# A change to a kernel

A Trainium2 kernel in Tile for eight cores. Each change is traced through the code before it is run; then its result is given, and at the end why.

## The inputs

From the reference program:

~~~python
kernel_name = 'mk_macaron_d2_jaxref_r8_441be5'
~~~

The reference program's inputs, by name, type and shape, before any split over the cores:

~~~text
L0_attn_x: bfloat16 [8, 512, 128]
L0_attn_qkv_weight: bfloat16 [384, 128]
L0_attn_qkv_weight_mask: bfloat16 [384, 128]
L0_attn_out_weight: bfloat16 [128, 128]
L0_attn_out_weight_mask: bfloat16 [128, 128]
L0_attn_out_bias: bfloat16 [128]
L0_attn_out_bias_mask: bfloat16 [128]
L0_ffn_W_base: bfloat16 [128, 128]
L0_ffn_b_base: bfloat16 [128]
L0_ffn_Wd1: bfloat16 [8, 128, 32]
L0_ffn_bd1: bfloat16 [8, 32]
L0_ffn_Wd2: bfloat16 [8, 32, 128]
L0_ffn_bd2: bfloat16 [8, 128]
L0_ffn_Wa_down: bfloat16 [8, 128, 64]
L0_ffn_ba_down: bfloat16 [8, 64]
L0_ffn_Wa_up: bfloat16 [8, 64, 128]
L0_ffn_ba_up: bfloat16 [8, 128]
L1_attn_conv_kernel: bfloat16 [3, 1, 128]
L1_attn_A_log: bfloat16 [128, 16]
L1_attn_W_bc: bfloat16 [128, 32]
L1_attn_b_bc: bfloat16 [32]
L1_attn_Dcoeff: bfloat16 [128]
L1_attn_W_dt: bfloat16 [128, 64]
L1_attn_b_dt: bfloat16 [64]
L1_attn_W_dtp: bfloat16 [64, 128]
L1_attn_b_dtp: bfloat16 [128]
L1_ffn_gate_w: bfloat16 [128, 8]
L1_ffn_bias: bfloat16 [8]
L1_ffn_up_w: bfloat16 [8, 128, 512]
L1_ffn_up_b: bfloat16 [8, 512]
L1_ffn_down_w: bfloat16 [8, 512, 128]
L1_ffn_down_b: bfloat16 [8, 128]
L1_ffn_sw_up: bfloat16 [128, 512]
L1_ffn_sb_up: bfloat16 [512]
L1_ffn_sw_down: bfloat16 [512, 128]
L1_ffn_sb_down: bfloat16 [128]
~~~

## The kernel

This version passes the check below. Parts that the changes do not touch are left out, as marked.

~~~python
from contextlib import ExitStack
import numpy as np
import ml_dtypes
import concourse.bass as bass
from concourse import mybir
F32 = mybir.dt.float32
BF = mybir.dt.bfloat16
I32 = mybir.dt.int32
U32 = mybir.dt.uint32
A = mybir.AluOpType
AF = mybir.ActivationFunctionType
X = mybir.AxisListType.X
# ... lines 13 to 37 left out
def kernel(tc, ins, outs):
    nc = tc.nc
    V, S, G, T, SY = nc.vector, nc.scalar, nc.gpsimd, nc.tensor, nc.sync
# ... lines 41 to 45 left out
    with (
        tc.sbuf_pool(name="cp", bufs=1) as cp,
        tc.sbuf_pool(name="wp", bufs=2) as wp,
        tc.sbuf_pool(name="w1", bufs=1) as w1,
        ExitStack() as outer,
    ):
        P = {}
        def psum(stack, tag, nbig, nacc, nsmall):
            P["big"] = stack.enter_context(tc.psum_pool(name="pb" + tag, bufs=nbig))
            P["acc"] = stack.enter_context(tc.psum_pool(name="pa" + tag, bufs=nacc))
            P["small"] = stack.enter_context(tc.psum_pool(name="ps" + tag, bufs=nsmall))
        def big(dt=F32):
            return P["big"].tile([128, 1024], dt, name="big")
        def accum(shape=(128, 512), dt=F32):
            return P["acc"].tile(list(shape), dt, name="accum")
        def small(shape=(128, 512), dt=F32):
            return P["small"].tile(list(shape), dt, name="small")
# ... lines 63 to 100 left out
        hb = cp.tile([128, 128], BF, name="hb")
        SY.dma_start(out=hb[:], in_=ins[L0F + "b_base"][:].partition_broadcast(128))
# ... lines 103 to 150 left out
        onesf = cp.tile([128, 1], F32, name="onesf")
        V.memset(onesf[:], 1.0)
# ... lines 153 to 155 left out
        xa = [cp.tile([128, 2, 128], F32, name=f"xa{h}") for h in range(2)]
        xc = [cp.tile([128, 2, 128], F32, name=f"xc{h}") for h in range(2)]
        def vecprep(vr, name):
            pv = small((128, 32), BF)
# ... lines 160 to 166 left out
        Ghi = cp.tile([128, 2, 128], BF, name="Ghi")
        Glo = cp.tile([128, 2, 128], BF, name="Glo")
        cbl = cp.tile([128, 2], F32, name="cbl")
        b2 = cp.tile([128, 8], F32, name="b2")
        sq = cp.tile([128, 8], F32, name="sq")
        nlen = cp.tile([128, 1], F32, name="nlen")
        V.memset(nlen[:], -512.0)
# ... lines 174 to 182 stand in the diff
            pw = small((128, 256), BF)
            for g in range(2):
                T.transpose(pw[:, g * 128:(g + 1) * 128], Wd2[:, g, :], ident)
            pwv = pw[:].rearrange("p (g c) -> p g c", g=2)
            V.tensor_copy(out=W2T[:], in_=pwv)
            V.tensor_scalar(out=W2n[:], in0=W2T[:], scalar1=-2.0, scalar2=None, op0=A.mult)
            return None
        def prep_gg():
            pg = big()
            for g in range(2):
                T.matmul(pg[:, g * 128:(g + 1) * 128], lhsT=W2T[:, g, :], rhs=W2T[:, g, :], start=(g == 0), stop=(g == 1), skip_group_check=True)
            return pg
# ... lines 195 to 201 stand in the diff
            for g in range(2):
                T.matmul(pb[:, g * 4:g * 4 + 4], lhsT=W2T[:, g, :], rhs=bb[:, 4 * g:4 * g + 4], start=(g == 0), stop=(g == 1), skip_group_check=True)
            V.tensor_scalar(out=b2[:], in0=P["bd2c"], scalar1=2.0, scalar2=None, op0=A.mult)
            V.tensor_tensor(out=sq[:], in0=P["bd2c"], in1=P["bd2c"], op=A.mult)
            V.scalar_tensor_tensor(out=cbm[:], in0=pb[:].rearrange("p (g c) -> p g c", g=2), scalar=2.0,
                                   in1=esum.unsqueeze(1).to_broadcast([128, 2, 4]), op0=A.mult, op1=A.mult)
# ... lines 208 to 210 left out
        def prep_bt():
            pw = big(BF)
            for c in range(4):
                T.transpose(pw[:, c * 128:(c + 1) * 128], gwt[:, c, :], ident)
            S.copy(out=WT[:].rearrange("p c o -> p (c o)"), in_=pw[:, 0:512])
        def prep_b():
            for c in range(4):
                V.scalar_tensor_tensor(out=gwt[:, c, :], in0=wqm[:, c, :], scalar=0.0, in1=wq[:, c, :], op0=A.is_gt, op1=A.mult)
            V.scalar_tensor_tensor(out=ob[:, 0, :], in0=ob[:, 1, :], scalar=0.0, in1=ob[:, 0, :], op0=A.is_gt, op1=A.mult)
# ... lines 220 to 226 left out
        def prep_c():
            G.memset(wpad[:], 0.0)
            G.memset(wpad[:, :, 8:9], 1.0)
            V.tensor_tensor(out=gw[:], in0=gw[:], in1=gwr[:], op=A.subtract)
            V.tensor_copy(out=gw[0:1, :], in_=gb[:])
        def prep_up(es):
            for e in es:
                V.tensor_tensor(out=upw[:, e, :], in0=upw[:, e, :], in1=r0[:, e, :], op=A.subtract)
                G.tensor_copy(out=upw[0:1, e, :], in_=r0[0:1, e, :])
# ... lines 236 to 246 left out
        def prep_rep():
            bbc = P["bbc"]
            prp = small((128, 2))
# ... lines 250 to 252 left out
        def prep_dt():
            pw2 = small((128, 128), BF)
# ... lines 255 to 258 left out
        def prep_wc():
            wdtT, bdt, vb = P["wdtT"], P["bdt"], P["vb"]
            pw3 = small((128, 132))
# ... lines 262 to 264 left out
            V.tensor_tensor(out=bc[:], in0=vb[:, 3:4], in1=pw3[:, 128:129], op=A.add)
        def prep_sel():
            G.tensor_copy(out=wrep[:], in_=wbc[:].rearrange("p (a n) -> p a n", a=2).unsqueeze(3).to_broadcast([128, 2, 16, 8]))
# ... lines 268 to 270 left out
            for g in range(16):
                G.tensor_tensor(out=asel[:, g, :, :], in0=esel[:, g, :].rearrange("p (n d) -> p n d", d=8),
                                in1=nega[:].unsqueeze(2).to_broadcast([128, 16, 8]), op=A.mult)
        H = (slice(0, 256), slice(256, 512))
        ACTE, PEE, DVEE = mybir.EngineType.Activation, mybir.EngineType.PE, mybir.EngineType.DVE
        xn1 = [cp.tile([128, 2, 128], BF, name=f"xn1{h}") for h in range(2)]
        for t_ in xn1:
            G.memset(t_[:, :, 0:1], 1.0)
        def layernorm(src, one=None, act=False, between=None):
            mv, rs = ln_stats(src, act)
            if between is not None:
                between()
            return ln_apply(src, mv, rs, one)
        def ln_stats(src, act=False):
            st = wp.tile([128, 2, 6], F32, name="st")
            mv = wp.tile([128, 2, 2], F32, name="mv")
            ve = wp.tile([128, 2], F32, name="ve")
            rs = wp.tile([128, 2], F32, name="rs")
            for t in range(2):
                V.bn_stats(out=st[:, t, :], in_=src[:, t, :])
            for t in range(2):
                V.bn_aggr(out=mv[:, t, :], in_=st[:, t, :])
            if act:
                S.activation(out=ve[:], in_=mv[:, :, 1], func=AF.Ln, bias=epsc[:])
                S.activation(out=rs[:], in_=ve[:], func=AF.Exp, scale=-0.5)
            else:
                G.tensor_scalar(out=ve[:], in0=mv[:, :, 1], scalar1=EPS, scalar2=None, op0=A.add)
                G.tensor_tensor(out=rs[:], in0=ve[:], in1=nhalf[:, 0:2], op=A.pow)
            return mv, rs
        def ln_apply(src, mv, rs, one=None):
            xn = wp.tile([128, 2, 128], BF, name="xn") if one is None else xn1[one]
            lo = 0 if one is None else 1
            for t in range(2):
                V.tensor_scalar(out=xn[:, t, lo:128], in0=src[:, t, lo:128], scalar1=mv[:, t, 0:1], scalar2=rs[:, t:t + 1],
                                op0=A.subtract, op1=A.mult)
            return xn
        def xpose(xn, wide=False):
            p = big(BF) if wide else small((128, 256), BF)
            for t in range(2):
                T.transpose(p[:, t * 128:(t + 1) * 128], xn[:, t, :], ident)
            return p[:, 0:256]
        def bias_add(x, b):
            G.tensor_tensor(out=x[:], in0=x[:], in1=b.unsqueeze(1).to_broadcast([128, 2, 128]), op=A.add)
        class L0:
# ... lines 315 to 320 left out
            def norm(self, h, lnsrc=None, act=True):
                xn = layernorm(self.x[h] if lnsrc is None else lnsrc, act=act)
                bias_add(self.x[h], hb[:])
                return xn
            def hidden(self, h, xn, wide=True):
                xT = self.xT[h]
                p = xpose(xn, wide)
                V.tensor_scalar(out=xT[:], in0=p, scalar1=1.0, scalar2=0.0, op0=A.mult, op1=A.add, accum_out=self.sx[h][:])
            def hidden_mm(self, h, act=True, wide=True):
                if act == 2:
                    p = big()
                    ph = [p[:, 0:256], p[:, 512:768]]
                else:
                    ph = [big()[:, 0:256] if wide else small((128, 256))[:] for g in range(2)]
                for g in range(2):
                    if g == 0 or wide:
                        T.matmul(ph[g], lhsT=Wd1[:, 4 * g:4 * g + 4, :].rearrange("p e h -> p (e h)"), rhs=self.xT[h][:], start=True, stop=True)
                for g in range(2):
                    if g == 1 and not wide:
                        T.matmul(ph[g], lhsT=Wd1[:, 4 * g:4 * g + 4, :].rearrange("p e h -> p (e h)"), rhs=self.xT[h][:], start=True, stop=True)
                    if act == 2 or (act and g == 0):
                        S.activation(out=self.hT[h][g][:], in_=ph[g], func=AF.Relu, bias=P["bd1c"][:, g:g + 1])
                    else:
# ... lines 344 to 350 stand in the diff
                T.matmul(pr[:, sl], lhsT=W2n[:, g, :], rhs=xT[:], start=True, stop=False)
                T.matmul(pr[:, sl], lhsT=Ghi[:, g, :], rhs=hT[:], start=False, stop=False)
                T.matmul(pr[:, sl], lhsT=Glo[:, g, :], rhs=hT[:], start=False, stop=True)
                junk = wp.tile([128, 256], BF, name="junk")
                V.scalar_tensor_tensor(out=junk[:], in0=pr[:, sl], scalar=cbl[:, g:g + 1], in1=hT[:], op0=A.add, op1=A.mult,
                                       accum_out=self.ls[h][:, g:g + 1])
            def front(self, h, lnsrc=None, act=True):
                xn = self.norm(h, lnsrc, act)
# ... lines 359 to 365 stand in the diff
                    T.matmul(pl[:], lhsT=self.sx[h][:], rhs=b2[:], start=False, stop=False, skip_group_check=True)
                    for g in range(2):
                        T.matmul(pl[:, 4 * g:4 * g + 4], lhsT=self.ls[h][:, g:g + 1], rhs=nesum, start=False, stop=(h == 1 and g == 1), skip_group_check=True)
                mx = wp.tile([1, 8], F32, name="mx")
                ix = wp.tile([1, 8], U32, name="ix")
                V.max_with_indices(out_max=mx[:], out_indices=ix[:], in_=pl[:])
                wauf = Wau[:].rearrange("p e o -> p (e o)")
                wadf = Wad[:].rearrange("p e r -> p (e r)")
                pos = []
                for h in range(2):
                    po = big()
                    for t in range(2):
                        sl = slice(t * 128, (t + 1) * 128)
                        T.matmul(po[:, sl], lhsT=self.xT[h][:, sl], rhs=Wbase[:], start=(t == 0), stop=False, skip_group_check=True)
                    pos.append(po)
                wait()
                idx = nc.values_load(ix[0:1, 0:1], engines=[PEE, ACTE], min_val=0, max_val=7, skip_runtime_bounds_check_because="max_index over eight values is in 0..7")
# ... lines 383 to 389 stand in the diff
                    for t in range(2):
                        sl = slice(t * 128, (t + 1) * 128)
                        T.matmul(pos[h][:, sl], lhsT=aT[0:65, h * 256 + t * 128:h * 256 + t * 128 + 128], rhs=wauf[0:65, bass.ds(idx * 128, 128)],
                                 start=False, stop=(t == 1), skip_group_check=True)
                late()
                for h in range(2):
                    for t in range(2):
                        V.scalar_tensor_tensor(out=self.dst[h][:, t, :], in0=pos[h][:, t * 128:(t + 1) * 128], scalar=0.5, in1=self.x[h][:, t, :],
                                               op0=A.mult, op1=A.add)
                    after(h)
# ... lines 400 to 402 left out
        G.memset(kz[:], 0.0)
        va = cp.tile([128, 4, 16, 9], BF, name="va")
        ot = cp.tile([128, 4, 128], BF, name="ot")
        okc = cp.tile([128, 2], F32, name="okc")
# ... lines 407 to 415 left out
        def at_xT(h, xn, wide):
            bias_add(xa[h], ob[:, 0, :])
            p = xpose(xn, wide)
            xT = wp.tile([128, 256], BF, name="axT")
            V.tensor_copy(out=xT[:], in_=p)
            return xT
        def at_exp(hooks):
            steps = [(ih, jp, m, gp) for ih in range(2) for jp in range(2) for m in range(4) for gp in range(2)]
            n = len(steps) // 2
            def qk(i):
                ih, jp, m, gp = steps[i]
                pst = big()
# ... lines 428 to 435 left out
            for i, (ih, jp, m, gp) in enumerate(steps):
                if i % n == 0:
                    po = accum((128, 2, 144))
                pe = wp.tile([128, 2, 2, 256], BF, name="pe", bufs=3)
                S.activation(out=pe[:].rearrange("p u j i -> p (u j i)"), in_=psts[i][:], func=AF.Exp, scale=SCALE)
                if i + 3 < len(steps):
                    psts.append(qk(i + 3))
# ... lines 443 to 453 left out
        def at_norm(k, po):
            pv4 = po[:].rearrange("p b (h c) -> p b h c", c=9)
            den = pv4[:, :, :, 8]
            rc = wp.tile([128, 2, 16], F32, name="rc")
# ... lines 458 to 461 left out
            ge = wp.tile([128, 2, 16], F32, name="ge")
            V.tensor_scalar(out=ge[:], in0=den, scalar1=DEN_LO, scalar2=None, op0=A.is_ge)
            ok = wp.tile([128, 2, 16], F32, name="ok")
            V.scalar_tensor_tensor(out=ok[:], in0=den, scalar=DEN_HI, in1=ge[:], op0=A.is_le, op1=A.mult, accum_out=okc[:, k:k + 1])
        def at_flip(k, wide=True):
            p = xpose(ot[:, 2 * k:2 * k + 2, :], wide)
            oT = wp.tile([128, 256], BF, name="oT")
            V.tensor_copy(out=oT[:], in_=p)
            return oT
        def at_proj(k, oT):
            pp = small((128, 256))
            for t in range(2):
                sl = slice(t * 128, (t + 1) * 128)
                T.matmul(pp[:, sl], lhsT=oT[:, sl], rhs=WT[:, 3, :], start=True, stop=True)
            for t in range(2):
                V.tensor_tensor(out=xc[k][:, t, :], in0=pp[:, t * 128:(t + 1) * 128], in1=xa[k][:, t, :], op=A.add)
        def at_true_max():
            qa = w1.tile([128, 512], BF, name="qa")
            V.tensor_tensor(out=qa[:], in0=qm[:, 0, :], in1=qm[:, 1, :], op=A.add)
            V.tensor_tensor(out=qa[:], in0=qa[:], in1=qm[:, 2, :], op=A.add)
            V.tensor_tensor(out=qa[:], in0=qa[:], in1=qm[:, 3, :], op=A.add)
            with tc.For_i(0, 16) as h:
                qz = w1.tile([128, 512], BF, name="qz")
                V.tensor_scalar(out=qz[:], in0=qa[:], scalar1=hmask[:, bass.ds(h, 1)], scalar2=None, op0=A.mult)
                for ib in range(4):
                    s2 = big()
                    T.matmul(s2[:, 0:512], lhsT=qz[:, ib * 128:(ib + 1) * 128], rhs=kT[:], start=True, stop=True)
                    nm = wp.tile([128, 1], F32, name="nm")
                    V.reduce_max(out=nm[:], in_=s2[:, 0:512], axis=X)
                    V.tensor_scalar(out=nm[:], in0=nm[:], scalar1=-SCALE, scalar2=None, op0=A.mult)
                    p2 = wp.tile([128, 512], BF, name="p2")
                    dn = wp.tile([128, 1], F32, name="dn")
                    S.activation(out=p2[:], in_=s2[:, 0:512], func=AF.Exp, bias=nm[:], scale=SCALE, accum_out=dn[:])
                    pt = small((128, 512), BF)
                    for jb in range(4):
                        T.transpose(pt[:, jb * 128:(jb + 1) * 128], p2[:, jb * 128:(jb + 1) * 128], ident)
                    p2t = wp.tile([128, 512], BF, name="p2t")
                    V.tensor_copy(out=p2t[:], in_=pt[:])
                    o2 = small((128, 8))
# ... lines 501 to 503 left out
                    V.reciprocal(out=dn[:], in_=dn[:])
                    V.tensor_scalar(out=ot[:, ib, bass.ds(h * 8, 8)], in0=o2[:], scalar1=dn[:], scalar2=None, op0=A.mult)
        upf = upw[:].rearrange("p e i -> p (e i)")
        dnf = dnw[:].rearrange("p e i -> p (e i)")
        class MoE:
# ... lines 509 to 516 left out
            def flip(self, h, xn):
                p = xpose(xn)
                V.tensor_copy(out=self.xT[h][:], in_=p)
            def clear(self):
                for a in self.acc:
                    G.memset(a[:], 0.0)
# ... lines 523 to 527 left out
            def gate_mm(self, h):
                pz = small((128, 2, 8))
# ... lines 530 to 532 left out
            def score(self, pz):
                sg = wp.tile([128, 2, 8], F32, name="sg")
                S.activation(out=sg[:], in_=pz[:], func=AF.Tanh, scale=0.5)
                return sg
            def mask(self, h, pz):
                m8 = wp.tile([128, 2, 8], F32, name="m8")
# ... lines 539 to 543 left out
            def weigh_ops(self, h, sg):
                wv = self.wv[h]
                sm = wp.tile([128, 2], F32, name="sm")
                return [
                    lambda: V.scalar_tensor_tensor(out=wv[:], in0=sg[:], scalar=1.0, in1=self.mk[h][:], op0=A.add, op1=A.mult),
                    lambda: V.reduce_sum(out=sm[:], in_=wv[:], axis=X),
                    lambda: V.tensor_scalar(out=sm[:], in0=sm[:], scalar1=2e-6, scalar2=None, op0=A.add),
                    lambda: V.reciprocal(out=sm[:], in_=sm[:]),
                    lambda: (V.tensor_tensor(out=wv[:], in0=wv[:], in1=sm[:].unsqueeze(2).to_broadcast([128, 2, 8]), op=A.mult),
                             G.tensor_copy(out=wpad[:, 2 * h:2 * h + 2, 0:8], in_=wv[:])),
                ]
            def tokens(self, halves):
                pcn = small((1, 8))
                n = len(halves) * 2
                for i, (h, t) in enumerate((h, t) for h in halves for t in range(2)):
                    T.matmul(pcn[:], lhsT=onesf[:], rhs=self.mk[h][:, t, :], start=(i == 0), stop=(i == n - 1))
# ... lines 560 to 563 left out
            def rank_ops(self, pcn, prior=None):
# ... lines 565 to 567 left out
                both = wp.tile([1, 16], F32, name="both")
                pk = w1.tile([1, 1], F32, name="pkf")
                pki = w1.tile([1, 1], I32, name="pki")
                self.key, self.kx, self.ix, self.pk = key, kx, ix, pki
                def keys():
                    if prior is None:
                        V.tensor_tensor(out=key[:], in0=pcn[:], in1=order, op=A.add)
                    else:
                        V.scalar_tensor_tensor(out=key[:], in0=prior[:], scalar=2.0 ** -10, in1=pcn[:], op0=A.mult, op1=A.add)
# ... lines 577 to 589 left out
            def up(self, e, h, amid=None):
                shared = isinstance(e, int)
                h2 = wp.tile([128, 4, 256], BF, name="h2s", bufs=2) if shared else wp.tile([128, 4, 256], BF, name="h2", bufs=4)
                pu = big()
                for c in range(4):
                    T.matmul(pu[:, c * 256:(c + 1) * 256], lhsT=upf[:, c * 128:c * 128 + 8 * 512 + 128][:, bass.ds(e * 512, 128)],
                             rhs=self.xT[h][:], start=True, stop=True)
                    if c == 1 and amid is not None:
                        amid()
                S.activation(out=h2[:].rearrange("p c i -> p (c i)"), in_=pu[:], func=AF.Gelu)
                return h2
            def down(self, e, h2, pd, first=True):
                for t in range(2):
                    sl = slice(t * 128, (t + 1) * 128)
                    for c in range(4):
                        T.matmul(pd[:, sl], lhsT=h2[:, c, sl], rhs=dnf[:, c * 128:c * 128 + 8 * 512 + 128][:, bass.ds(e * 512, 128)],
# ... lines 606 to 613 stand in the diff
                V.tensor_copy(out=wT[:], in_=pw[:])
                return wT
            def shared_end(self, h, pd, wT, init=True):
                for t in range(2):
                    sl = slice(t * 128, (t + 1) * 128)
                    T.matmul(pd[:, sl], lhsT=wT[:, sl], rhs=dnb[:], start=False, stop=True, skip_group_check=True)
                acc = self.acc[h][:].rearrange("p t d -> p (t d)")
                if init:
                    V.tensor_copy(out=acc, in_=pd[:])
                else:
                    V.tensor_tensor(out=acc, in0=pd[:], in1=acc, op=A.add)
            def index(self, k):
                return nc.values_load(self.ix[0:1, k:k + 1], engines=[PEE, DVEE], min_val=0, max_val=7,
                                      skip_runtime_bounds_check_because="max_index over eight values is in 0..7")
            def slot(self, e, h, init=False):
                h2 = self.up(e, h)
                pd = accum((128, 256))
                self.down(e, h2, pd)
                return lambda: self.combine(e, h, pd, init)
            def combine(self, e, h, pd, init):
                for f in self.combine_ops(e, h, pd, init):
                    f()
            def combine_ops(self, e, h, pd, init=False):
                return [lambda t=t: self.combine_t(e, h, pd, init, t) for t in range(2)]
            def combine_t(self, e, h, pd, init, t):
# ... lines 639 to 642 left out
                if init:
                    V.tensor_scalar(out=acc[:, t, :], in0=pd[:, sl], scalar1=w, scalar2=None, op0=A.mult)
                else:
                    V.scalar_tensor_tensor(out=acc[:, t, :], in0=pd[:, sl], scalar=w, in1=acc[:, t, :], op0=A.mult, op1=A.add)
            def rest(self, halves, more4, more6, after=lambda: None):
                with tc.If(more4, preferred_fallthrough_block=False):
# ... lines 649 to 657 left out
                    after()
# ... lines 659 to 661 left out
            def final_ops(self, h):
                acc = self.acc[h]
                ma = wp.tile([128, 2], F32, name="ma")
                return [
                    lambda: V.tensor_reduce(out=ma[:], in_=acc[:], axis=X, op=A.max, apply_absolute_value=True),
                    lambda: V.tensor_scalar(out=ma[:], in0=ma[:], scalar1=2.0, scalar2=2e-5, op0=A.mult, op1=A.add),
                    lambda: V.reciprocal(out=ma[:], in_=ma[:]),
                ] + [lambda t=t: V.scalar_tensor_tensor(out=self.dst[h][:, t, :], in0=acc[:, t, :], scalar=ma[:, t:t + 1], in1=self.x[h][:, t, :],
                                                        op0=A.mult, op1=A.add) for t in range(2)]
# ... lines 671 to 678 left out
        be = cp.tile([128, 16, 258], BF, name="be")
        vg = cp.tile([128, 16, 256], BF, name="vg")
        hs0 = cp.tile([128, 16, 258], BF, name="hs0")
        G.memset(al[:, :, 0:2], 0.0)
        G.memset(al[:, :, 257:258], 0.0)
        G.memset(be[:, :, 0:2], 0.0)
        G.memset(be[:, :, 257:258], 0.0)
# ... lines 686 to 688 left out
        def mb_conv(a, b):
            n = b - a
            pc = small()
            for k in range(3):
                T.matmul(pc[:, 0:n], lhsT=cdiag[:, k, :], rhs=xp[:, a + k:b + k], start=(k == 0), stop=(k == 2))
            th = wp.tile([128, 257], F32, name="th")
# ... lines 695 to 698 left out
        def mb_dt(a, b, pc, th):
            n = b - a
            V.tensor_tensor(out=u2[:, a:b], in0=th[:, 0:n], in1=pc[:, 0:n], op=A.mult)
            pd = small()
            T.matmul(pd[:, 0:n], lhsT=Wc[:], rhs=u2[:, a:b], start=True, stop=True)
            et = wp.tile([128, 257], F32, name="et")
            S.activation(out=et[:, 0:n], in_=pd[:, 0:n], func=AF.Exp, bias=bc[:])
            S.activation(out=dt[:, a:b], in_=et[:, 0:n], func=AF.Ln, bias=1.0)
        def mb_bc(a, b):
            n = b - a
            pbc, pcc = accum(), small()
# ... lines 710 to 714 left out
        def mb_v(a, b, pbc):
            V.tensor_tensor(out=v[:, a:b], in0=dt[:, a:b], in1=xp[:, 1 + a:1 + b], op=A.mult)
            V.tensor_scalar(out=Br[:, a:b], in0=pbc[:, 0:b - a], scalar1=bcrep[:, 0:1], scalar2=None, op0=A.add)
        def lhs(w, g):
            return w[:, g, :, :].rearrange("p n d -> p (n d)")
        def mb_alpha(q, c, apart=False):
            n, a = LEN[c], BEG[c]
            b = a + n
            if apart:
                pa, pv = accum()[:], small()[:]
            else:
                pg = big()
                pa, pv = pg[:, 0:512], pg[:, 512:1024]
# ... lines 728 to 737 left out
        def mb_scan(q, c, eng=None):
# ... lines 739 to 741 left out
            else:
                hst = wp.tile([128, 2, 258], BF, name="hs", bufs=3)
                hs = hst[:]
            flat = lambda ap: ap.rearrange("p k l -> p (k l)")
            V.tensor_tensor_scan(out=flat(hs), data0=flat(al[:, 2 * q:2 * q + 2, :]), data1=flat(be[:, 2 * q:2 * q + 2, :]),
                                 initial=0.0, op0=A.mult, op1=A.add)
            (eng or G).tensor_tensor(out=chs[:, 2 * q:2 * q + 2, a:a + n], in0=hs[:, :, 2:2 + n],
                                     in1=Cr[:, a:a + n].unsqueeze(1).to_broadcast([128, 2, n]), op=A.mult)
        def mb_mid_alpha():
            pg = small((128, 32))
            for g in range(16):
                T.matmul(pg[:, g:g + 1], lhsT=lhs(asel, g), rhs=dt[:, 255:256], start=True, stop=True)
            for g in range(16):
                T.matmul(pg[:, 16 + g:17 + g], lhsT=esel[:, g, :], rhs=v[:, 255:256], start=True, stop=True)
            alm = wp.tile([128, 16], F32, name="alm")
            S.activation(out=alm[:], in_=pg[:, 0:16], func=AF.Exp)
            return alm, pg
        def mb_mid(alm, pg):
            bem = wp.tile([128, 16], F32, name="bem")
            h255 = be[:, :, 1]
            return [
                lambda: V.tensor_tensor(out=bem[:], in0=pg[:, 16:32], in1=Br[:, 255:256].to_broadcast([128, 16]), op=A.mult),
                lambda: V.tensor_tensor(out=alm[:], in0=alm[:], in1=hs0[:, :, 256], op=A.mult),
                lambda: V.tensor_tensor(out=h255, in0=alm[:], in1=bem[:], op=A.add),
                lambda: V.tensor_tensor(out=chs[:, :, 255], in0=h255, in1=Cr[:, 255:256].to_broadcast([128, 16]), op=A.mult),
            ]
        def mb_y(h, py, lo=0, hi=16):
# ... lines 769 to 777 left out
        def mb_add(h, py):
            for t in range(2):
                V.tensor_tensor(out=xc[h][:, t, :], in0=py[:, t * 128:(t + 1) * 128], in1=xa[h][:, t, :], op=A.add)
# ... lines 781 to 786 left out
        M = lambda *e: tc.manual_schedule(engines=set(e))
# ... lines 788 to 790 left out
        G.tensor_scalar(out=hb[:], in0=hb[:], scalar1=0.5, scalar2=None, op0=A.mult)
        for h in range(2):
            G.tensor_tensor(out=xa[h][:], in0=xb[:, h, :, :], in1=hb[:].unsqueeze(1).to_broadcast([128, 2, 128]), op=A.add)
        fa, fc = L0(xa, xa), L0(xc, xa)
        fr = []
        with M(ACTE, PEE, DVEE):
            warm(8)
            lns = [ln_stats(xb[:, h, :, :], act=True) for h in range(2)]
            xns = [ln_apply(xb[:, 0, :, :], *lns[0])]
            prep_g()
            warm(1)
            fa.hidden(0, xns[0])
# ... lines 803 to 818 stand in the diff
            pk, pq = big(), big()
            for c, p in ((1, pk), (0, pq)):
                T.matmul(p[:, 0:256], lhsT=WT[:, c, :], rhs=xT[:], start=True, stop=True)
            pk, pq = pk[:, 0:256], pq[:, 0:256]
            at_kz(0, 0, pk, S.copy)
            at_qm(0, 0, pq)
            at_kz(0, 1, pk, S.copy)
            S.copy(out=kT[:, H[0]], in_=pk)
            for g in (2, 3):
                at_kz(0, g, kT[:, H[0]], G.tensor_copy)
            at_qm(0, 1, pq)
            at_v(0, xT, small((128, 256)))
            xn = ln_apply(xa[1], *fr[1])
            at_qm(0, 2, pq)
            at_qm(0, 3, pq)
        def front1a():
            fr.append(at_xT(1, xn, False))
        def front1b():
            pkq = small()
            for c in (1, 0):
                T.matmul(pkq[:, 256 - 256 * c:512 - 256 * c], lhsT=WT[:, c, :], rhs=fr[2][:], start=True, stop=True)
            V.tensor_copy(out=kT[:, H[1]], in_=pkq[:, 0:256])
            for g in range(4):
                at_kz(1, g, kT[:, H[1]], G.tensor_copy)
# ... lines 843 to 845 left out
        with M(ACTE, PEE):
            at_exp({
                -1: front1a,
                0: front1b,
                2: lambda: at_v(1, fr[2], small((128, 256))),
# ... lines 851 to 854 left out
                10: prep_wc,
                11: lambda: prep_up([8, 0, 1, 2, 3]),
                13: lambda: prep_up([4, 5, 6, 7]),
                17: lambda: st8.update(oT=at_flip(0, False)),
                18: lambda: (at_proj(0, st8["oT"]), st8.update(xn=fc.norm(0, act=False))),
                23: lambda: fc.hidden(0, st8["xn"], wide=False),
                24: lambda: fc.hidden_mm(0, act=False, wide=False),
# ... lines 862 to 875 stand in the diff
            for h in range(2):
                at_proj(h, at_flip(h))
            for h in range(2):
                fc.front(h)
        first.close()
        psum(outer, "2", 2, 2, 2)
        xo = [w1.tile([128, 2, 128], BF, name=f"xo{h}") for h in range(2)]
        md, mf = MoE(xa, xa), MoE(xc, xo)
# ... lines 884 to 890 stand in the diff
                md.flip(h, xns[h])
            sgs, pz = [], [md.gate_mm(0)]
            for f in md.mask(0, pz[0]):
                f()
            def second():
                pz.append(md.gate_mm(1))
                for f in md.mask(1, pz[1]):
                    f()
                sgs.append(md.score(pz[0]))
            h2s = [md.up(8, 0, second)]
            sgs.append(md.score(pz[1]))
            md.rank(md.tokens([0, 1]))
            h2s.append(md.up(8, 1))
            pds = small((128, 256))
            md.down(8, h2s[0], pds)
            for h in range(2):
                md.weigh(h, sgs[h])
# ... lines 908 to 953 stand in the diff
            mb_alpha(0, 0, True)
            mb_c(0, 255, pbc[1])
            ln1 = ln_stats(xa[1], act=True)
            mb_be(0, 0)
            mb_scan(0, 0)
            mb_alpha(1, 0)
            xn = ln_apply(xa[1], *ln1)
            mb_be(1, 0)
            mb_alpha(2, 0)
            mb_in(1, xpose(xn), True)
# ... lines 964 to 968 left out
        with M(ACTE, DVEE, PEE):
# ... lines 970 to 973 left out
            mb_be(3, 0, G)
# ... lines 975 to 984 left out
            mb_be(6, 0, G)
# ... lines 986 to 1000 left out
            mb_be(2, 1, G)
            mid[3]()
            py = mb_y(0, accum((128, 256)))
# ... lines 1004 to 1006 left out
            mb_be(5, 1, G)
            mb_scan(2, 1)
            mb_add(0, py)
            xn = mf.norm(0, act=True, between=lambda: mb_scan(3, 1))
# ... lines 1011 to 1014 left out
            mf.flip(0, xn)
# ... lines 1016 to 1022 left out
            pd = accum((128, 256))
            mf.down(8, h2, pd)
            weave(mf.rank_ops(pcn, md.key), mf.weigh_ops(0, sg))
            mb_be(7, 1)
            wT = mf.shared_bias(0)
            mb_scan(6, 1)
            mf.shared_end(0, pd, wT)
            mb_scan(7, 1, V)
            py = mb_y(1, small((128, 256)), 0, 12)
            val, es = mf.leaders(mybir.ALL_ENGINES)
        mf.rest((0,), val >= 5 * 4096, lambda: val >= 7 * 4096)
        with M(ACTE, DVEE, PEE):
            h2s = [mf.up(es[0], 0)]
            mb_y(1, py, 12)
            h2s.append(mf.up(es[1], 0))
            h2s.append(mf.up(es[2], 0))
            pdA, pdB = accum(), accum()
            pds = [pd[:, sl] for sl in H for pd in (pdA, pdB)]
            dn = lambda i: mf.down(es[i], h2s[i], pds[i], first=(i < 2))
            cb = [f for i in range(4) for f in mf.combine_ops(es[i], 0, pds[i])]
            dn(0)
            h2s.append(mf.up(es[3], 0))
            mb_add(1, py)
            xn = mf.norm(1)
            cb[0]()
            mf.flip(1, xn)
            cb[1]()
            dn(1)
# ... lines 1051 to 1056 left out
            hu = [mf.up(e, 1) for e in es[:2]]
            dn(2)
            dn(3)
            hu.append(mf.up(8, 1))
            tot = mf.tokens([1])
            pd = [small((128, 256))]
            mf.down(es[0], hu[0], pd[0])
            weave(mf.weigh_ops(1, sg), cb[4:8])
            u4 = w1.tile([1, 1], I32, name="u4")
            u6 = w1.tile([1, 1], I32, name="u6")
            def beyond(u, r):
                uj = wp.tile([1, 8], F32, name="uj")
                V.scalar_tensor_tensor(out=uj[:], in0=mf.key[:], scalar=mf.kx[:, r:r + 1], in1=tot[:], op0=A.is_lt, op1=A.mult, accum_out=u[:])
            hu.append(mf.up(es[2], 1))
            weave(mf.final_ops(0), [lambda: beyond(u4, 3), lambda: beyond(u6, 5)])
            wT = mf.shared_bias(1)
            hu.append(mf.up(es[3], 1))
            pd.append(accum((128, 256)))
            mf.down(es[1], hu[1], pd[1])
            pd.append(accum((128, 256)))
            mf.down(8, hu[2], pd[2])
            mf.combine(es[0], 1, pd[0], True)
            mf.combine(es[1], 1, pd[1], False)
            mf.shared_end(1, pd[2], wT, init=False)
            BC = "counts of at most 1024 picks"
            load = lambda u: nc.values_load(u[0:1, 0:1], min_val=0, max_val=1 << 12, skip_runtime_bounds_check_because=BC)
            pd.append(small((128, 256)))
            mf.down(es[2], hu[3], pd[3])
            mf.combine(es[2], 1, pd[3], False)
            more4 = load(u4)
            pd.append(accum((128, 256)))
            mf.down(es[3], hu[4], pd[4])
            mf.combine(es[3], 1, pd[4], False)
# ... lines 1090 to 1099 left out
~~~

## The check

Each version is built for the chip and then run in the instruction-level simulator with its race detector on. The run must end, and the outputs must be finite and agree with the reference within bounds. A version can fail by a data race, a semaphore race, a deadlock, NaN or inf, wrong values, a read of memory that it has not written, or a refusal by the build. The simulator fills memory that was never written with NaN and refuses most reads of bytes that still belong to an earlier tile. Tile gives a tile its slot at its first write; tiles of one tag take their slots in the order in which the code first writes them, while other ready work may be reordered; a deadlock over slots is found when the kernel is built.

## Change 1, to the kernel above

~~~diff
--- before.py
+++ after.py
@@ -174,9 +174,9 @@
         gm = cp.tile([128, 2, 128], F32, name="gm")
         bb = cp.tile([128, 8], BF, name="bb")
         cbm = cp.tile([128, 2, 4], F32, name="cbm")
-        def warm(n):
+        def warm(n, where=big):
             if n > 0:
-                pt = big()
+                pt = where()
                 for _ in range(n):
                     T.matmul(pt[:, 0:512].rearrange("p (a c) -> p a c", a=4), lhsT=wz[:], rhs=wz[:].unsqueeze(1).to_broadcast([128, 4, 128]), start=True, stop=True)
         def prep_g():
@@ -195,7 +195,6 @@
         def prep_h(pg):
             V.tensor_tensor(out=gm[:], in0=pg[:, 0:256].rearrange("p (g c) -> p g c", g=2), in1=blk.unsqueeze(1).to_broadcast([128, 2, 128]), op=A.mult)
             S.copy(out=Ghi[:], in_=gm[:])
-            G.tensor_tensor(out=Glo[:], in0=gm[:], in1=Ghi[:], op=A.subtract)
         def prep_s():
             V.tensor_copy(out=bb[:], in_=P["bd2c"])
             pb = small((128, 8))
@@ -344,7 +343,7 @@
                         V.tensor_scalar(out=self.hT[h][g][:], in0=ph[g], scalar1=P["bd1c"][:, g:g + 1], scalar2=0.0, op0=A.add, op1=A.max)
             def loss(self, h, wide=True):
                 for g in range(2):
-                    self.loss_g(h, g, big() if wide and g == 0 else small())
+                    self.loss_g(h, g, big() if wide and (g == 0 or h == 1) else small())
             def loss_g(self, h, g, pr):
                 xT, hT = self.xT[h], self.hT[h][g]
                 sl = slice(0, 256)
@@ -359,7 +358,7 @@
                 self.hidden(h, xn)
                 self.hidden_mm(h, act)
                 self.loss(h)
-            def tail(self, after=lambda h: None, wait=lambda: None, fill=0, late=lambda: None):
+            def tail(self, after=lambda h: None, wait=lambda: None, fill=lambda: None, late=lambda: None):
                 pl = accum((1, 8))
                 T.matmul(pl[:], lhsT=nlen[:], rhs=sq[:], start=True, stop=False, skip_group_check=True)
                 for h in range(2):
@@ -383,7 +382,7 @@
                 pa = small((64, 512))
                 for h in range(2):
                     T.matmul(pa[:, H[h]], lhsT=wadf[:, bass.ds(idx * 64, 64)], rhs=self.xT[h][:], start=True, stop=True)
-                warm(fill)
+                fill()
                 for h in range(2):
                     S.activation(out=aT[0:64, H[h]], in_=pa[:, H[h]], func=AF.Relu, bias=P["bac"][:, bass.ds(idx, 1)])
                 for h in range(2):
@@ -606,8 +605,8 @@
                                  start=(first and c == 0 and t == 0), stop=(c == 3), skip_group_check=True)
             def shared_up(self, h):
                 return self.up(8, h)
-            def shared_bias(self, h):
-                pw = small((128, 256), BF)
+            def shared_bias(self, h, where=small):
+                pw = where((128, 256), BF)
                 for t in range(2):
                     T.transpose(pw[:, t * 128:(t + 1) * 128], wpad[:, 2 * h + t, :], ident)
                 wT = wp.tile([128, 256], BF, name="wT")
@@ -803,16 +802,17 @@
             pg = prep_gg()
             vec = vecprep(vra, "veca")
             P["bd1c"], P["bd2c"], P["bac"] = vec[:, 0:2], vec[:, 2:10], vec[0:64, 10:18]
+            prep_h(pg)
             fa.hidden_mm(0, 2)
             xns.append(ln_apply(xb[:, 1, :, :], *lns[1]))
-            prep_h(pg)
             fa.hidden(1, xns[1])
+            V.tensor_tensor(out=Glo[:], in0=gm[:], in1=Ghi[:], op=A.subtract)
             prep_s()
             fa.hidden_mm(1, 2)
             warm(1)
             fa.loss(0)
             fa.loss(1)
-            fa.tail(lambda h: fr.append(ln_stats(xa[h], act=True)), lambda: (prep_b(), warm(2)), 1, prep_bt)
+            fa.tail(lambda h: fr.append(ln_stats(xa[h], act=True)), lambda: (prep_b(), warm(2)), lambda: warm(1), prep_bt)
             warm(8)
             xT = at_xT(0, ln_apply(xa[0], *fr[0]), True)
             warm(1)
@@ -862,14 +862,25 @@
                 26: lambda: fc.loss_g(0, 0, small()),
                 28: lambda: fc.loss_g(0, 1, small()),
             })
-        oT1 = at_flip(1)
-        pok = accum((1, 2))
-        T.matmul(pok[:], lhsT=onesf[:], rhs=okc[:], start=True, stop=True)
-        at_proj(1, oT1)
-        oki = wp.tile([1, 1], I32, name="oki")
-        okj = wp.tile([1, 2], F32, name="okj")
-        V.tensor_scalar(out=okj[:], in0=pok[:], scalar1=1.0, scalar2=0.0, op0=A.mult, op1=A.add, accum_out=oki[:])
-        fc.front(1)
+        with M(ACTE, PEE, DVEE):
+            warm(3)
+            oT1 = at_flip(1)
+            warm(1)
+            at_proj(1, oT1)
+            pok = accum((1, 2))
+            T.matmul(pok[:], lhsT=onesf[:], rhs=okc[:], start=True, stop=True)
+            ln1 = ln_stats(xc[1], act=True)
+            oki = wp.tile([1, 1], I32, name="oki")
+            okj = wp.tile([1, 2], F32, name="okj")
+            V.tensor_scalar(out=okj[:], in0=pok[:], scalar1=1.0, scalar2=0.0, op0=A.mult, op1=A.add, accum_out=oki[:])
+            warm(8)
+            xn = ln_apply(xc[1], *ln1)
+            bias_add(xc[1], hb[:])
+            fc.hidden(1, xn)
+            warm(2)
+            fc.hidden_mm(1)
+            fc.loss(1)
+            warm(2)
         good = nc.values_load(oki[0:1, 0:1], min_val=0, max_val=8192, skip_runtime_bounds_check_because="a count of 8192 flags")
         with tc.If(good < 8192, preferred_fallthrough_block=False):
             at_true_max()
@@ -884,7 +895,7 @@
         md.clear()
         with M(ACTE, PEE, DVEE):
             lns = []
-            fc.tail(lambda h: lns.append(ln_stats(xa[h], act=True)))
+            fc.tail(lambda h: lns.append(ln_stats(xa[h], act=True)), lambda: warm(2, small), lambda: warm(2, small), lambda: warm(7, small))
             xns = [ln_apply(xa[h], *lns[h], one=h) for h in range(2)]
             S.preload_act_table_set(GELU)
             for h in range(2):
@@ -908,46 +919,49 @@
             val, es = md.leaders(mybir.ALL_ENGINES)
         md.rest((0, 1), val >= 5 * 4096, lambda: val >= 7 * 4096)
         with M(ACTE, PEE, DVEE):
-            U = [md.up(e, 0) for e in es]
-            p = [accum((128, 256)), accum((128, 256))]
-            md.down(es[0], U[0], p[0])
-            md.combine(es[0], 0, p[0], False)
+            p = []
+            def dn(k, h):
+                p.append(accum((128, 256)))
+                md.down(es[k], U[4 * h + k], p[-1])
+            def cm(k, h):
+                md.combine(es[k], h, p[4 * h + k], False)
+            U = [md.up(e, 0) for e in es[:2]]
+            wT = [md.shared_bias(h, accum) for h in range(2)]
+            U.append(md.up(es[2], 0))
+            md.shared_end(0, pds, wT[0], init=False)
+            U.append(md.up(es[3], 0))
+            dn(0, 0)
+            cm(0, 0)
             U.append(md.up(es[0], 1))
-            md.down(es[1], U[1], p[1])
-            wT = md.shared_bias(0)
-            md.combine(es[1], 0, p[1], False)
-            md.shared_end(0, pds, wT, init=False)
-            p.append(accum((128, 256)))
-            md.down(es[2], U[2], p[2])
-            md.combine(es[2], 0, p[2], False)
-            p.append(accum((128, 256)))
-            md.down(es[3], U[3], p[3])
-            md.combine(es[3], 0, p[3], False)
+            dn(1, 0)
+            cm(1, 0)
+            dn(2, 0)
+            cm(2, 0)
+            dn(3, 0)
+            cm(3, 0)
             U.append(md.up(es[1], 1))
             md.final(0)
             ln0 = ln_stats(xa[0])
             U.append(md.up(es[2], 1))
-            p.append(accum((128, 256)))
-            md.down(es[0], U[4], p[4])
-            md.combine(es[0], 1, p[4], False)
             pds = small((128, 256))
             md.down(8, h2s[1], pds)
             U.append(md.up(es[3], 1))
-            wT = md.shared_bias(1)
+            dn(0, 1)
+            md.shared_end(1, pds, wT[1], init=False)
+            cm(0, 1)
+            warm(5, accum)
             xn = ln_apply(xa[0], *ln0)
             px = xpose(xn)
-            p.append(accum((128, 256)))
-            md.down(es[1], U[5], p[5])
-            md.shared_end(1, pds, wT, init=False)
+            dn(1, 1)
             mb_in(0, px)
             S.preload_act_table_set(EXPLN)
             cv = mb_conv(0, 255)
-            md.combine(es[1], 1, p[5], False)
-            for k in (2, 3):
-                p.append(accum((128, 256)))
-                md.down(es[k], U[4 + k], p[4 + k])
-                md.combine(es[k], 1, p[4 + k], False)
+            cm(1, 1)
+            dn(2, 1)
+            cm(2, 1)
+            dn(3, 1)
             mb_dt(0, 255, *cv)
+            cm(3, 1)
             md.final(1)
             pbc = mb_bc(0, 255)
             mb_v(0, 255, pbc[0])
~~~

### Trace

1. The hunks, in order.
 - `warm(n, where=big)`: the warm tile comes from a chosen PSUM tag.
 - `prep_h`: loses the GpSimd write of `Glo`.
 - `loss`: for h == 1, both g take `big()`; g == 1 used `small()` before.
 - `tail`: `fill` becomes a callable.
 - `shared_bias(h, where=small)`: its tile tag becomes selectable.
 - `fa` front: `prep_h(pg)` moves before `fa.hidden_mm(0, 2)`, and `Glo` is written by VectorE after `fa.hidden(1, ...)`.
 - After `at_exp`: flip, projection and second front move into a manual block over ACT, PE and DVE, with warms; `fc.front(1)` is expanded.
 - `fc.tail`: gains three warms on `small`.
 - `md` expert phase: reordered, with helpers `dn` and `cm`, both `shared_bias` calls early on `accum`, and a `warm(5, accum)`.

2. Shapes and names. `warm` slices `pt[:, 0:512]`. `small()` and `accum()` default to (128, 512) F32, which is 2048 bytes or one bank, so the slice fits and one matmul stays in one bank. Both functions read `P[...]` at call time, so after `psum(outer, "2", 2, 2, 2)` they use the new pools. `where((128, 256), BF)` fits `accum(shape, dt)`. All four calls of `tail` and `warm` agree with the new signatures: `fa.tail(..., lambda: warm(1), prep_bt)` and the `fc.tail` lambdas.

3. `Glo` on VectorE. Is it written before its first read, and is the operand legal? `gm` is F32 in SBUF, `Ghi` BF in SBUF, `Glo` BF in SBUF, all starting at partition 0 with equal shapes [128, 2, 128]. The first reader is `T.matmul(pr[:, sl], lhsT=Glo[:, g, :] ...` in `fa.loss(0)`, and the new write stands before it. VectorE waits on ACT's `S.copy(out=Ghi[:], in_=gm[:])`; ACT waits on VectorE's earlier `gm`. ACT's later relu in `hidden_mm(0, 2)` waits on PE, which waits on `xT` from `fa.hidden(0)`, earlier on VectorE. Every edge points backward in program order. The formula is unchanged.

4. First-phase `big` slots. The first call of `psum` is left out. The passing `fa.tail` keeps two `pos` tiles live while `warm(2)` takes a third, so at least 3 `big` slots exist. Front: `pg` is released by `gm` and by nothing later, now earlier than before. `hidden_mm(1, 2)` takes one, `warm(1)` one, `loss(0)` g0 one, `loss(1)` g0 and g1 two more. Each earlier tile is released by a relu, by its own matmul, or by the `scalar_tensor_tensor` that follows it. No tile stays held across a later allocation. `pr[:, 0:256]` sits in the first bank of a `big` tile, so the three-matmul group with one start remains in one bank.

5. The new block after `at_exp`. `warm(3)` and `at_flip(1)` take `big` slots; the last `at_exp` scores are consumed by ACT's Exp issued earlier. `at_flip(1)` reads `ot[:, 2:4, :]`, whose producer call sits in lines left out of `at_exp`, but the old code read the same bytes at the same point. `at_proj(1, oT1)` takes `small`; the preceding small, from hook 28, is consumed by the VectorE op in `loss_g`. `pok` takes `accum`; the preceding holder, `po`, is read by `at_norm`, which also writes `okc` and precedes.

6. Is `fc.front(1)` reproduced exactly? Old: `layernorm(xc[1], act=True)`, `bias_add(xc[1], hb)`, `hidden`, `hidden_mm`, `loss`. New: `ln_stats(xc[1], act=True)`, `ln_apply`, `bias_add`, `fc.hidden(1, xn)`, `fc.hidden_mm(1)`, `fc.loss(1)`. The statistics come after `at_proj` wrote `xc[1]`, and the in-place GpSimd add comes after both readers of the unbiased value, an ordering Tile derives from the accesses. `oki` is still written before `values_load(oki...)`. Rebinding `xn` is harmless: `front1a` used the old one at hook -1.

7. Slots there: `hidden_mm(1)` with act=True takes two `big`; `loss(1)` takes two more. With three, the second loss tile needs a relu finished. Both relus (ACT for g0, DVE for g1) are issued before the loss ops on DVE, so PE waits on work that does not wait on PE's later matmuls. Closed.

8. `fc.tail` with 2/2/2. `pos` holds both `big` slots, so a `big` warm would hang; does `small` avoid that? `wait` takes small tile one, `pa` small two, `fill` reuses one once its own matmuls end. `late` needs a slot: `fill`'s is free after PE, and `pa`'s after the ACT relus. Those relus come before the `pos` matmuls that precede `late`. `pl` holds only an `accum`. No wait closes into a cycle.

9. `md` phase, first half; slots are big 2, accum 2, small 2, `h2` 4, `wT` 2. `U[0]`, `U[1]` take both `big`. The two `shared_bias` tiles take both `accum` slots; each is freed by the VectorE copy into `wT`. They read `wpad` for h = 0 and 1, and `md.weigh(h, sgs[h])` ran for both before the block. Two `wT` buffers hold both results; the next `wT` write is `mf.shared_bias(0)`, after both are consumed.

10. `shared_end(0, pds, wT[0], init=False)` adds onto `acc`, cleared by `md.clear()`. Its matmuls use start=False on the bank that `md.down(8, h2s[0], pds)` opened. The PSUM page of the Trainium skill says that only a `first_mm` write into that same bank clears its bits; `wT` transposes now go to `accum`, hence other banks, and the two small slots are separate banks. The partial sum survives.

11. Indices by hand. `U` is filled e0, e1, e2, e3 for h = 0, then e0 after `cm(0, 0)`, e1, e2, e3 for h = 1: `U[4*h+k]` is right. `p` grows only in `dn`, in order (0,0)..(3,0),(0,1)..(3,1), so `p[4*h+k]` is right. `warm(5, accum)` adds nothing to `p`. The `h2` slot for `U[4]` is freed by `dn(0, 0)`, which is issued before it; `U[5]` needs `dn(1, 0)`, `U[6]` `dn(2, 0)`, `U[7]` `dn(3, 0)`, all issued earlier.

12. `accum` rotation: `dn(2, 0)` needs `cm(0, 0)`, issued earlier; the same spacing holds through `dn(3, 0)`. `dn(0, 1)` needs a tile freed by `cm(2, 0)`. `warm(5, accum)` needs the one freed by `cm(3, 0)`, also earlier on DVE. `dn(1, 1)` then needs the warm's slot or `cm(0, 1)`, both earlier. `dn(2, 1)` follows with p[5]'s `cm(1, 1)` issued. `mb_bc` takes `accum` after `cm(3, 1)`.

13. `small` rotation: `pds` for h = 1 opens after `shared_end(0)`; `xpose` takes the other for `px`; `shared_end(1)` is issued before `mb_in`. `mb_conv`'s tile and `mb_dt`'s tile follow with `px` consumed. `mb_in` is partly left out, but `p[5]` alone was and is uncombined there.

14. Is anything finalised too soon? `md.final(0)` follows `shared_end(0)` and `cm(0..3, 0)`; `md.final(1)` follows `shared_end(1)` and `cm(0..3, 1)`. The sum is only reordered in fp32. The later `dn = lambda i: ...` rebinds the name after its last use here.

15. Weighing. No read precedes its writer, no slot cycle appears, and indices match. The riskiest new access is the pair of early `shared_bias` tiles on `accum` together with `warm(5, accum)`; it closes on `V.tensor_copy(out=wT[:], in_=pw[:])` and on `cm(3, 0)` standing before the warm. The forecast is a pass, with residual doubt in left-out slot users such as `mb_in`.

Verdict before the run: it passes the check (chance of passing: 87 in 100).

### Result

The version passed the check.

## Why change 1 passed

A near version deadlocked:

~~~text
concourse.bass_interp.DeadlockException: Deadlock detected!
Tile big_1461 (needed by I-1462, InstMatmult from kernel.py::181) is waiting for a slot of tag 'big' (without tag= or offset=, a tile's tag is its name) of pool 'pb2' (bufs=2); all of that tag's slots are held by big_1455, big_1458.
If the tiles on a line above must be live at the same time, raise bufs= for their tag or give some of them another tag.
Core 0, ins I-1463, InstMatmult from kernel.py::181 deadlocked waiting for instruction I-1462, InstMatmult from kernel.py::181 to start in instruction I-1463
[cut]
~~~

From that version to this one (the hunks that bear on the fault; 3 others are left out):

~~~diff
--- before.py
+++ after.py
@@ -175,7 +175,7 @@
         bb = cp.tile([128, 8], BF, name="bb")
         cbm = cp.tile([128, 2, 4], F32, name="cbm")
-        def warm(n):
+        def warm(n, where=big):
             if n > 0:
-                pt = big()
+                pt = where()
                 for _ in range(n):
                     T.matmul(pt[:, 0:512].rearrange("p (a c) -> p a c", a=4), lhsT=wz[:], rhs=wz[:].unsqueeze(1).to_broadcast([128, 4, 128]), start=True, stop=True)
@@ -359,5 +359,5 @@
                 self.hidden_mm(h, act)
                 self.loss(h)
-            def tail(self, after=lambda h: None, wait=lambda: None, fill=0, late=lambda: None):
+            def tail(self, after=lambda h: None, wait=lambda: None, fill=lambda: None, late=lambda: None):
                 pl = accum((1, 8))
                 T.matmul(pl[:], lhsT=nlen[:], rhs=sq[:], start=True, stop=False, skip_group_check=True)
@@ -383,5 +383,5 @@
                 for h in range(2):
                     T.matmul(pa[:, H[h]], lhsT=wadf[:, bass.ds(idx * 64, 64)], rhs=self.xT[h][:], start=True, stop=True)
-                warm(fill)
+                fill()
                 for h in range(2):
                     S.activation(out=aT[0:64, H[h]], in_=pa[:, H[h]], func=AF.Relu, bias=P["bac"][:, bass.ds(idx, 1)])
@@ -896,5 +896,5 @@
         with M(ACTE, PEE, DVEE):
             lns = []
-            fc.tail(lambda h: lns.append(ln_stats(xa[h], act=True)), lambda: warm(2), 2, lambda: warm(7))
+            fc.tail(lambda h: lns.append(ln_stats(xa[h], act=True)), lambda: warm(2, small), lambda: warm(2, small), lambda: warm(7, small))
             xns = [ln_apply(xa[h], *lns[h], one=h) for h in range(2)]
             S.preload_act_table_set(GELU)
~~~

The place where it could most easily have broken is `fc.tail`, which runs after `psum(outer, "2", 2, 2, 2)`, so tag `big` has two slots. `tail` appends two `po = big()` tiles to `pos`; both stay live until the final `V.scalar_tensor_tensor(out=self.dst[h]...`, which follows `wait()`, `fill()` and `late()`. A `big` warm at `wait()` or `fill()` asks for a third slot while PE must pass it before the `pos` matmuls can finish.

The line that keeps it right is `fc.tail(..., lambda: warm(2, small), lambda: warm(2, small), lambda: warm(7, small))`, with `pt = where()`. There `small` holds only `pa`, so one of its two slots is left for the warms.

The near version had `lambda: warm(2), 2, lambda: warm(7)`, all on `big`. Its message says `big_1461` waits on pool `pb2` (bufs=2), held by `big_1455` and `big_1458`: likely the two `po` tiles, with the first `warm(2)` as the requester, since I-1462 and I-1463 are both warm matmuls. The rule that decides, a tag's slots cannot exceed `bufs`, comes from the message and the code. The build found the cycle, so nothing reached a chip.

The trace in hindsight. The forecast was right. Step 8 decided it: "`pos` holds both `big` slots, so a `big` warm would hang" is the near version's fault.

Step 10 is false in "only a `first_mm` write into that same bank clears its bits": the PSUM page says a transpose of 1- or 2-byte elements also clears the bank's bits, whatever its flag. Its conclusion stands, because the BF transposes go to `accum` banks.

Step 2 is false in "All four calls of `tail` and `warm`": `tail` alone has two calls and `warm` many more.

Step 4's slot count is an inference, since the first `psum` call is left out; steps 5 and 13 also rest partly on left-out lines. The pass settles their build-time slot doubts, not chip behaviour.

To carry over. When a filler tile is added inside a routine reused under a second set of pools, count the tiles of its tag that stay live across the call against that pool's `bufs`, for each caller separately.
